# A change to a kernel

A Trainium2 kernel in raw Bass. Each change is traced through the code before it is run; then its result is given, and at the end why.

## The inputs

The reference program's inputs, by name, type and shape:

~~~text
x: float32 [64, 64, 16, 16]
L0_conv_gamma1: float32 [64]
L0_conv_beta1: float32 [64]
L0_conv_w1: float32 [64, 64, 3, 3]
L0_conv_gamma2: float32 [64]
L0_conv_beta2: float32 [64]
L0_conv_w2: float32 [64, 64, 3, 3]
L0_conv_pat: int32 [3, 3]
L0_ffn_router_w: float32 [8, 64]
L0_ffn_w1: float32 [8, 682, 64]
L0_ffn_w2: float32 [8, 64, 682]
L0_ffn_w3: float32 [8, 682, 64]
~~~

## The kernel

This version passes the check below. Parts that the changes do not touch are left out, as marked.

~~~python
from contextlib import ExitStack
import concourse.bass as bass
from concourse import mybir
ALU = mybir.AluOpType
ACT = mybir.ActivationFunctionType
AX = mybir.AxisListType
F32 = mybir.dt.float32
F32R = mybir.dt.float32r
BF16 = mybir.dt.bfloat16
I32 = mybir.dt.int32
ROUND = 1.5 * 2.0 ** 23
LEVELS = 15.0
NOT_CHOSEN = -1e30
def conv_moe_kernel(nc, x, gamma1, beta1, w1, gamma2, beta2, w2, pat, router_w, ew1, ew2, ew3, out):
    N, C, H, W = x.shape
    E, HID, _ = ew1.shape
    HW = H * W
    HALF = N // 2
    S = 512
    IMG = S // HW
    NS = HALF * HW // S
    G = S // 128
    GH = 2 * G
    NP = NS // 2
    GP = 2 * GH
    TOK = N * HW
    TAPS = 9
    ROW = C + 2
    T = 512
    TH = T // 2
    REG = TOK + T
    DUMMY = E * REG
    SNAPS = (4, 6, 8, 10, 12, 14, NS)
    FULL = [(2 * TOK * n // NS - E * (T - 1)) // T // 2 * 2 for n in SNAPS]
    AHEAD = SNAPS[0] + 2
    NF = FULL[-1]
    NH = ((2 * TOK - NF * T) // TH + E - 1 + 1) // 2 * 2
    NT = NF + NH // 2
    NPAD = E * (TH // 128)
    HT = HID // 128
    HR = HID - HT * 128
    KT = HT + 1
    WST = (2 * HT + 1) * 128
    LV = len(SNAPS)
    TAIL3 = 64
    assert NS == 16 and C == 64 and E == 8 and KT == 6 and HR <= 64 and NT % 2 == 0 and NPAD % 4 == 0
# ... lines 47 to 51 left out
    w2sc = nc.dram_tensor("expert_w2", [E * 128, KT * C], F32).ap()
    with ExitStack() as ctx:
        def sb(name, shape, dt=F32):
            return ctx.enter_context(nc.sbuf_tensor(name, shape, dt))
        def sem(name):
            return ctx.enter_context(nc.semaphore(name))
        bank = [ctx.enter_context(nc.psum_tensor(f"bank{i}", [128, 512], F32)) for i in range(8)]
# ... lines 59 to 63 left out
        before = sb("before", [128, 128], BF16)
        ident_bf = sb("ident_bf", [128, 128], BF16)
# ... lines 66 to 75 left out
        xb = sb("x_all", [128, NS * S])
        yb = sb("y_and_rows", [128, NS * GH * ROW])
        rows_all = yb[:, :].rearrange("p (s g r) -> p s g r", s=NS, g=GH)
        cb = sb("conv1_all", [128, NS * S])
        gb = sb("gamma_beta", [128, 4])
        bn = sb("bn_stats", [128, 2, NS, 6])
        mv = sb("bn_mean_var", [128, 2, 2])
        mv2 = sb("bn_moments", [128, 2, 2])
        bt = sb("bn_tmp", [128, 2, 4])
        aff = sb("bn_affine", [128, 2, 2])
        wc = sb("conv_w", [C, 2, C * TAPS])
        wmax = sb("conv_w_max", [C, 2])
# ... lines 88 to 95 stand in the diff
        qpad = [sb(f"quant_padded{u}", [128, IMG, H + 2, W + 2], BF16) for u in range(2)]
        sq = sb("squares", [128, 2, S])
        wide = sb("rstd_wide", [128, GP, C])
        st = sb("stats", [128, 4, GP])
        x1 = [sb(f"x1_{u}", [128, S]) for u in range(2)]
        rows = [sb(f"rows_now{u}", [128, GH * ROW]) for u in range(2)]
        slot_f = sb("slot_f", [128, 2, GP])
        slot_all = sb("slot_all", [128, NS, 2 * GH], I32)
        slot = [sb(f"slot_now{u}", [128, 2 * GH], I32) for u in range(2)]
# ... lines 105 to 109 left out
        lg = sb("logits", [128, NS, GH, E])
        top2 = sb("second_minus_first", [128, NS, GH])
# ... lines 112 to 115 left out
        mm = sb("route_pref", [128, GP])
# ... lines 117 to 120 left out
        bases = sb("base_by_pair", [128, NP, E])
        counts = sb("base_by_level", [128, LV, E])
        gate = sb("gates", [128, 2, NS, GH])
        gsum = sb("gate_sum", [128, NS, GH])
# ... lines 125 to 130 left out
        tmap = sb("tile_map", [1, 4, 128], I32)
        padf = sb("pad_slot_f", [128, TH // 128, E])
        padi = sb("pad_slot", [128, TH // 128, E], I32)
        pads = [sb(f"pad_now{u}", [128, 1], I32) for u in range(2)]
        wr = sb("w13_rows", [128, 2, HT, C])
        wt = sb("w13_tail", [128, C])
        wr2 = sb("w2_rows", [C, HID])
        wsp = sb("w13_split", [128, 2 * HT + 1, 2, C], F32R)
        wstk = sb("w13_stacked", [128, WST], F32R)
        w2s = sb("w2_stacked", [128, KT, C])
        wbuf = [[sb(f"w13_{u}", [128, WST], F32R)[:, :] for u in range(2)]]
        w2buf = [[sb(f"w2_{u}", [128, KT, C])[:, :, :] for u in range(2)]]
        wbuf.append([wsp[:, :, :, :].rearrange("p t d c -> p (t d c)"), wstk[:, :]])
        w2buf.append([yb[:, u * KT * C:(u + 1) * KT * C].rearrange("p (k c) -> p k c", k=KT) for u in range(2)])
        free = [0]
        def carve(*shape):
            n = 1
            for d in shape:
                n *= d
            v = cb[:, free[0]:free[0] + n]
            free[0] += n
            assert free[0] <= NS * S
            if len(shape) == 1:
                return v
            names = "abc"[:len(shape)]
            return v.rearrange(f"p ({' '.join(names)}) -> p {' '.join(names)}",
                               **{names[i]: shape[i] for i in range(1, len(shape))})
# ... lines 158 to 164 stand in the diff
        dest_all = sb("dest_all", [128, NT, 4], I32)
        destc = [sb(f"dest_now{u}", [128, 4], I32) for u in range(2)]
        xT = [[sb(f"xT_{p}_{u}", [128, T], F32R) for u in range(2)] for p in ("hi_lo", "lo_hi")]
        RING = 4
        yk = [[yb[:, (RING * k + v) * GP * C:(RING * k + v + 1) * GP * C] for v in range(RING)] for k in range(2)]
        x_in = [sem(f"x_in{u}") for u in range(2)]
        small_in = sem("small_in")
        gb_in = sem("gamma_beta_in")
        const_p = sem("const_pool")
        const_v = sem("const_vector")
        zero_p = sem("zeroed_pool")
# ... lines 176 to 183 left out
        y_rdy = sem("y_ready")
        x_res = sem("x_plus_y_done")
        staged = sem("rows_staged")
        th_rdy = sem("tanh_ready")
        wm_rdy = sem("wmax_ready")
        wmt_rdy = sem("wmax_turned")
# ... lines 190 to 196 stand in the diff
        agg_rdy = sem("moments_ready")
        pr_rdy = sem("moments_paired")
        bsd_rdy = sem("bn_sd_ready")
        bva_rdy = sem("bn_var_ready")
        aff_rdy = sem("affine_ready")
        y_cen = sem("centred_copied")
        q_rdy = sem("quant_affine_ready")
        qp_rdy = sem("quant_padded_ready")
        cv_rdy = sem("conv_ready")
        c1_rdy = sem("conv1_copied")
        x1_rdy = sem("x1_ready")
        x1_kept = sem("x1_kept")
        rT_rdy = sem("rows_turned")
        lg_rdy = sem("logits_ready")
# ... lines 211 to 239 left out
        xt_rdy = sem("xT_ready")
        xt_sb = sem("xT_copied")
# ... lines 242 to 244 left out
        mul_rdy = sem("hidden_ready")
        w2_rdy = sem("w2_done")
        y_sb = sem("y_copied")
        ro_rdy = sem("rows_out_ready")
        yr_sb = sem("y_rows_ready")
# ... lines 250 to 262 left out
        def stripe(t, s):
            return t[:, bass.ds(s * S, S)]
# ... lines 265 to 279 left out
        def pairs(eng, step):
            step(0, first=True)
            with eng.Fori(1, NP - 2) as p:
                step(p)
            step(NP - 2, last=2)
            step(NP - 1, last=1)
        def tiles(eng, tile):
            tile(0, 0, (0, 0, 0), first=True)
# ... lines 288 to 296 left out
            with eng.Fori(NF // 2, NT // 2 - 1) as pair_:
                j = 2 * pair_
                tile(j, 0, (1, 1, 1))
                tile(j + 1, 1, (1, 1, 1))
# ... lines 301 to 307 stand in the diff
            return bank[6 + b % 2]
        cen_ps, bc_ps, var_ps = [bank[0:2], bank[2:4]], bank[4:6], bank[6:8]
        wmt_ps, wma_ps = bank[5][0:2, 0:C], bank[5][0:C, C:C + 2]
        sqs = [sq[:, :, :], cb[:, 0:2 * S].rearrange("p (u n) -> p u n", u=2)]
        rT_ps, lg_ps, pos_ps = bank[2:4], bank[4][:, 0:GP * E], bank[5][:, 0:(GP + 1) * E]
        fin_ps = [bank[0:2], bank[2:4]]
        def gate_of(k, p):
            return gate[:, k, bass.ds(2 * p, 2), :].rearrange("p a g -> p (a g)").unsqueeze(2).broadcast_to([128, GP, C])
        NSMALL = 2 + 1 + 1
        block = ctx.enter_context(nc.Block())
        @block.sync
        def _(sp):
            for p in range(NP):
                if p >= 2:
                    sp.wait_ge(x_in[p % 2], 32 * (p // 2))
                for h in range(2):
                    sp.dma_start(xb[64 * h:64 * h + 64, 2 * S * p:2 * S * (p + 1)]
                                 .rearrange("c (i p) -> c i p", i=2 * IMG), xv[h, p]).then_inc(x_in[p % 2], 16)
# ... lines 326 to 332 stand in the diff
                    sp.dma_start(gb[64 * h:64 * h + 64, k:k + 1],
                                 v.rearrange("(c a) -> c a", a=1)).then_inc(gb_in, 16)
            sp.wait_ge(const_v, 1)
            sp.dma_start(xs[DUMMY:DUMMY + TH, :].rearrange("(p g) c -> p g c", g=2),
                         pad_rows[:]).then_inc(dummy_out, 16)
            sp.wait_ge(w_zero, 1)
            def weights_in(e):
                for k, w in enumerate((ew1, ew3)):
                    we = w.rearrange("e h c -> e (h c)")
                    sp.dma_start(wr[:, k, :, :].rearrange("p t c -> p (t c)"),
                                 we[bass.ds(e, 1), 0:HT * 128 * C].rearrange("a (p n) -> (a p) n", p=128)
                                 ).then_inc(w_in, 16)
                    sp.dma_start(wt[TAIL3 * k:TAIL3 * k + HR, :],
                                 we[bass.ds(e, 1), HT * 128 * C:HID * C].rearrange("a (p n) -> (a p) n", p=HR)
                                 ).then_inc(w_in, 16)
            def weights2_in(e):
                sp.dma_start(wr2[:], ew2[bass.ds(e, 1), :, :].rearrange("a c h -> (a c) h")).then_inc(w2_in, 16)
            def weights_out(e):
                sp.dma_start(wsc[bass.ds(e * 128, 128), :], wstk[:].bitcast(F32)).then_inc(w_out, 16)
                sp.dma_start(w2sc[bass.ds(e * 128, 128), :], w2s[:].rearrange("p k c -> p (k c)")).then_inc(w_out, 16)
            weights_in(0)
            weights2_in(0)
            with sp.Fori(0, E - 1) as e:
                sp.wait_ge(ws_rdy, 2 * e + 2)
                weights_in(e + 1)
                sp.wait_ge(wt_sb, 4 * e + 4)
                weights2_in(e + 1)
                weights_out(e)
            sp.wait_ge(wt_sb, 4 * E)
            weights_out(E - 1)
            sp.wait_ge(dummy_out, 16)
            sp.wait_ge(tmap_rdy, 1)
            sp.wait_ge(w_out, 32 * E)
            def scattered(stripes):
                for u in range(2):
                    sp.wait_ge(scat[u], 16 * 2 * GH * (stripes // 2))
            def load_rows(j, u, two=0):
                sp.wait_ge(split_rdy, j + 1)
                n = T >> two
                for i in range(1 + two):
                    at = tmap[0:1, two, bass.ds(2 * j - 2 * NF + i if two else j, 1)]
                    src = sp.value_load(at, min_val=0, max_val=DUMMY if two else DUMMY - T)
                    sp.dma_start(xrow[u][:, 2 * i:2 * i + n // 128, :],
                                 xs[bass.ds(src, n), :].rearrange("(p g) c -> p g c", g=n // 128)
                                 ).then_inc(xr_in[i][u], 16)
            def load_weights(j, u, two=0, first=False):
                for i in range(1 + two):
                    at = tmap[0:1, 2 + two, bass.ds(2 * j - 2 * NF + i if two else j, 1)]
                    exp = sp.value_load(at, min_val=0, max_val=(E - 1) * 128)
                    if not first and i == 0:
                        sp.wait_ge(h1_rdy, KT * j - KT)
                    sp.dma_start(wbuf[i][u].bitcast(F32), wsc[bass.ds(exp, 128), :]).then_inc(wt_in[i][u], 16)
                    if not first and i == 0:
                        sp.wait_ge(w2_rdy, KT // 2 * j - KT // 2 + 2)
                    sp.dma_start(w2buf[i][u].rearrange("p k c -> p (k c)"), w2sc[bass.ds(exp, 128), :]
                                 ).then_inc(wt_in[i][u], 16)
            scattered(SNAPS[0])
            for u in range(2):
                load_rows(u, u)
                load_weights(u, u, first=True)
            for u in range(2):
                load_rows(2 + u, u)
            for level in range(LV):
                if level:
                    scattered(SNAPS[level])
                with sp.Fori(FULL[level - 1] // 2 - 1 if level else 1, FULL[level] // 2 - 1) as pair_:
# ... lines 399 to 402 left out
            sp.wait_ge(tmap_rdy, 2)
            for u in range(2):
                sp.wait_ge(pad_out[u], 16 * NPAD // 2)
            for u in range(2):
                load_weights(NF - 2 + u, u)
                load_rows(NF + u, u, two=1)
            with sp.Fori(NF // 2, NT // 2 - 1) as pair_:
                j = 2 * pair_
                for u in range(2):
                    load_weights(j + u, u, two=1)
                    load_rows(j + u + 2, u, two=1)
            for u in range(2):
                load_weights(NT - 2 + u, u, two=1)
            for u in range(2):
                sp.wait_ge(y_out[u], 64 * (NT // 2))
            def results(p, v):
                sp.wait_ge(fin_rdy, 2 * p + 2)
                for k in range(2):
                    sp.dma_start(yk[k][v].rearrange("q (i n) -> q i n", i=2),
                                 yout[bass.ds(p * 4 * S + k * TOK, 4 * S), :]
                                 .rearrange("(i q g) c -> q i (g c)", i=2, g=GH)).then_inc(yk_in[v], 16)
            with sp.Fori(0, NP // RING) as turn:
                for v in range(RING):
                    results(RING * turn + v, v)
            sp.wait_ge(o_out, 32 * NP)
        @block.gpsimd
        def _(pool):
            def made(ins, n=[0]):
                n[0] += 1
                ins.then_inc(p_step, 1)
                pool.wait_ge(p_step, n[0])
            made(nc.gpsimd.memset(ident[:], 0.0))
            made(nc.gpsimd.affine_select(out=ident[:], in_=ident[:], compare_op=ALU.not_equal, fill=1.0,
                                         base=0, pattern=[[-1, 128]], channel_multiplier=1))
            made(nc.gpsimd.tensor_copy(ident_bf[:], ident[:]))
            made(nc.gpsimd.memset(before[:], 1.0))
            made(nc.gpsimd.affine_select(out=before[:], in_=before[:], compare_op=ALU.is_gt, fill=0.0,
                                         base=0, pattern=[[1, 128]], channel_multiplier=-1))
            iota = lambda t, pattern, base, cm: made(nc.gpsimd.iota(t, pattern=pattern, base=base,
# ... lines 442 to 446 left out
            iota(pad_off[:], [[128, TH // 128], [0, E]], 0, 1)
            iota(token0[:], [[2 * S, 2], [1, GH]], 0, GH)
            made(nc.gpsimd.memset(ones_bf[:], 1.0))
            pool.sem_inc(const_p, 1)
# ... lines 451 to 457 stand in the diff
                wait_apart(pool, slot_rdy, s + 1)
                if not isinstance(s, int) or s >= 2:
                    wait_apart(pool, scat[u], (s - u) * 128)
                nc.gpsimd.tensor_copy(rows[u][:], rows_all[:, bass.ds(s, 1)].rearrange("p a g r -> p (a g r)"))
# ... lines 462 to 479 left out
            def scatter_y(j, u):
                wait_apart(pool, yr_sb, j + 3)
# ... lines 482 to 499 left out
            late = NS - AHEAD
# ... lines 501 to 525 left out
            with pool.Fori(0, NP // RING) as turn:
# ... lines 527 to 529 left out
        def _(act):
# ... lines 531 to 533 left out
            act.wait_ge(small_in, 16 * NSMALL)
            nc.scalar.activation(wc[:], wc[:], ACT.Tanh).then_inc(th_rdy, 1)
            def square(p):
                v = p % 2
                for u in range(2):
# ... lines 539 to 543 left out
                    nc.scalar.activation(stripe(yb, s), cen_ps[v][u][:], ACT.Copy).then_inc(y_cen, 1)
# ... lines 545 to 547 left out
            def levels(n):
                if n == 0:
                    act.wait_ge(wrec_rdy, 1)
                    for k in range(2):
                        ins = nc.scalar.activation(wc[:, k, :], wc[:, k, :], ACT.Copy, bias=0.5, scale=wrec[:, k:k + 1])
                elif n == 1:
                    act.wait_ge(wq_rdy, 1)
                    ins = nc.scalar.activation(wc[:], wc[:], ACT.Copy, bias=ROUND, scale=LEVELS)
# ... lines 556 to 577 stand in the diff
                                     bias=aff[:, l, 1:2], scale=aff[:, l, 0:1]).then_inc(q_rdy, 1)
            def keep_conv1(s, u):
                act.wait_ge(cv_rdy, s + 3)
                nc.scalar.activation(stripe(cb, s), conv_ps[u][:], ACT.Copy).then_inc(c1_rdy, 1)
            act.wait_ge(bva_rdy, 1)
            nc.scalar.activation(bt[:, 0, 1:2], bt[:, 0, 0:1], ACT.Sqrt).then_inc(bsd_rdy, 1)
            act.wait_ge(aff_rdy, 1)
            pipelined(act, lambda s, u: affine(0, s, u), keep_conv1, NS)
            act.wait_ge(bva_rdy, 2)
            nc.scalar.activation(bt[:, 1, 1:2], bt[:, 1, 0:1], ACT.Sqrt).then_inc(bsd_rdy, 1)
            act.wait_ge(aff_rdy, 2)
            def squares(p):
                for u in range(2):
                    s = 2 * p + u
                    act.wait_ge(x1_rdy, s + 3)
                    nc.scalar.activation(stripe(xb, s), x1[u][:], ACT.Copy).then_inc(x1_kept, 1)
# ... lines 594 to 596 left out
            def route(p, first=False, last=0):
                act.wait_ge(rsd_rdy, 2 * p + 1)
                nc.scalar.activation(st[:, 1, :], st[:, 0, :], ACT.Sqrt).then_inc(rsd_rdy, 1)
                if not last:
                    for u in range(2):
                        affine(1, 2 * p + 4 + u, u)
                if not first:
                    wait_apart(act, w_out, 32 * p)
                for b in range(3):
                    n = min(512, WST - 512 * b)
                    act.wait_ge(wt_ps, 4 * p + b + 1)
                    nc.scalar.activation(wstk[:, 512 * b:512 * b + n], w_bank(b)[:, 0:n],
                                         ACT.Copy).then_inc(wt_sb, 1)
                act.wait_ge(wt_ps, 4 * p + 4)
                nc.scalar.activation(w2s[:, 0:HT, :].rearrange("p k c -> p (k c)"), w_bank(3)[:, 0:HT * C],
                                     ACT.Copy)
                nc.scalar.activation(w2s[0:HR, HT, :], w_bank(3)[0:HR, HT * C:KT * C],
                                     ACT.Copy).then_inc(wt_sb, 1)
                if last != 1:
# ... lines 616 to 620 left out
            act.wait_ge(ex_go, 1)
            nc.scalar.activation(lg[:], lg[:], ACT.Exp).then_inc(ex_rdy, 1)
            nc.scalar.activation(top2[:], top2[:], ACT.Exp).then_inc(ex_rdy, 1)
            nc.scalar.activation(silu_first[:], half_col[:, 0:1], ACT.Silu)
            def silu(j, k):
# ... lines 626 to 638 stand in the diff
                nc.scalar.activation(ysb[u], y_ps[:], ACT.Copy).then_inc(y_sb, 1)
# ... lines 640 to 659 stand in the diff
                act.wait_ge(o_rdy, 2 * p + 6)
                for h in range(2):
                    act.dma_start(outv[h, bass.ds(p, 1)].rearrange("a c i p -> (a c) i p"),
                                  xb[64 * h:64 * h + 64, bass.ds(2 * S * p, 2 * S)]
                                  .rearrange("c (i p) -> c i p", i=2 * IMG)).then_inc(o_out, 16)
            with act.Fori(0, NP) as p:
                store(p)
        @block.vector
        def _(dve):
# ... lines 669 to 688 left out
            for s_ in (qp_rdy, x1_rdy, split_rdy, yr_sb):
                dve.sem_inc(s_, 2)
            dve.sem_inc(mul_rdy, 3)
            for s_ in (rn_rdy, ch_rdy, y_rdy):
# ... lines 693 to 713 left out
            V.tensor_reduce(wmax[:], wc[:], AX.X, ALU.max, apply_absolute_value=True).then_inc(wm_rdy, 1)
# ... lines 715 to 720 left out
            V.tensor_copy(wmax_spread[:], wmax_row[:].broadcast_to([2, C])).then_inc(wmr_rdy, 1)
# ... lines 722 to 733 left out
            def spread(p):
# ... lines 735 to 738 left out
                V.tensor_copy(wide[:], st[:, 2, :].unsqueeze(2).broadcast_to([128, GP, C])).then_inc(rstd_rdy, 1)
                c.end()
            def norm(p, u):
                s = 2 * p + u
                dve.wait_ge(bc_rdy, s + 3)
                dve.wait_ge(y_cen, s + 1)
                V.tensor_tensor(stripe(yb, s), stripe(yb, s), bc_ps[u][:], ALU.mult).then_inc(y_rdy, 1)
            def stats0(p):
                for u in range(2):
                    s = 2 * p + u
                    dve.wait_ge(y_rdy, s + 2)
                    V.bn_stats(bn[:, 0, s, :], stripe(yb, s))
            variance(0)
            dve.wait_ge(wma_rdy, 1)
            one(V.tensor_scalar(wrec[:], wma_ps, 2.0, None, ALU.mult))
            V.reciprocal(wrec[:], wrec[:]).then_inc(wrec_rdy, 1)
            spread(0)
            for p in range(1, NP):
                variance(p)
                norm(p - 1, 0)
                spread(p)
                norm(p - 1, 1)
                stats0(p - 1)
# ... lines 762 to 777 stand in the diff
            def batch_norm(l, of):
                one(V.bn_aggr(mv[:, l, :], bn[:, l].rearrange("p s n -> p (s n)")))
                V.tensor_copy(mv2[:, l, 0:1], mv[:, l, 0:1])
                V.scalar_tensor_tensor(mv2[:, l, 1:2], mv[:, l, 0:1], mv[:, l, 0:1], mv[:, l, 1:2],
# ... lines 782 to 785 left out
                one(V.tensor_copy(mv[:, l, :], bank[6][:, 0:2]))
# ... lines 787 to 795 left out
                one(V.tensor_scalar(t[:, 2:3], t[:, 2:3], gb[:, 2 * l:2 * l + 1], LEVELS * of, ALU.mult, ALU.mult))
                V.tensor_copy(aff[:, l, 0:1], t[:, 2:3])
                one(V.tensor_tensor(t[:, 3:4], mean, t[:, 2:3], ALU.mult))
                V.scalar_tensor_tensor(aff[:, l, 1:2], gb[:, 2 * l + 1:2 * l + 2], LEVELS, t[:, 3:4],
                                       ALU.mult, ALU.subtract).then_inc(aff_rdy, 1)
            q_chain = chain("vector_quant")
            def quant_round(l, s, u):
                dve.wait_ge(q_rdy, s + l * NS + 1)
                V.tensor_scalar(qt[u][:], qt[u][:], LEVELS, ROUND, ALU.min, ALU.add).then_inc(q_chain.sem, 1)
            def quant_pad(l, s, u):
                dve.wait_ge(q_chain.sem, s + l * NS + 1)
                dve.wait_ge(cv_rdy, s + l * NS + 1)
# ... lines 808 to 814 left out
            def stats1(s, u):
                dve.wait_ge(c1_rdy, s + 3)
                c = b_chain.begin(s, 1)
                c(V.bn_stats(bn[:, 1, bass.ds(s, 1), :].rearrange("p a n -> p (a n)"), stripe(cb, s)))
# ... lines 819 to 821 left out
            pipelined(dve, lambda s, u: quantise(0, s, u),
                      lambda s, u: None if isinstance(s, int) and s == 0 else stats1(s - 1, 1 - u), NS)
            stats1(NS - 1, 1)
            batch_norm(1, 1.0 / (LEVELS * LEVELS))
            r_chain = chain("vector_route")
            def add_conv(p, u):
                s = 2 * p + u
                dve.wait_ge(cv_rdy, s + NS + 3)
                dve.wait_ge(x_res, NS)
                dve.wait_ge(x1_kept, s + 1)
                dve.wait_ge(lg_rdy, p + 1)
                V.scalar_tensor_tensor(x1[u][:], conv_ps[u][:], 1.0 / (LEVELS * LEVELS), stripe(xb, s),
# ... lines 834 to 837 left out
            def route(p, first=False, last=0):
                c = r_chain.begin(p, 21)
                wideof = lambda a, n: a.unsqueeze(2).broadcast_to([128, a.shape[1], n])
# ... lines 841 to 843 left out
                def high():
                    dve.wait_ge(w_in, 64 * p + 64)
                    V.tensor_copy(wsp[:, 0:2 * HT, 0, :], wr_)
                    V.tensor_copy(wsp[:, 2 * HT, 0, :], wt[:]).then_inc(ws_rdy, 1)
                def low(n):
                    def work():
                        dve.wait_ge(ws_rdy, 2 * p + 1)
                        a = slice(4 * n, min(4 * n + 4, 2 * HT))
                        ins = V.tensor_tensor(wsp[:, a, 1, :], wr_[:, a], wsp[:, a, 0, :].bitcast(F32), ALU.subtract)
                        if 4 * n + 4 >= 2 * HT:
                            V.tensor_tensor(wsp[:, 2 * HT, 1, :], wt[:], wsp[:, 2 * HT, 0, :].bitcast(F32), ALU.subtract
                                            ).then_inc(ws_rdy, 1)
                    return work
                def norm_rows(u):
                    def work():
                        rows_s = rows_all[:, bass.ds(2 * p + u, 1)].rearrange("p a g r -> p (a g) r")
                        ins = V.tensor_tensor(rows_s[:, :, 0:C], rT_ps[u][:].rearrange("p (g c) -> p g c", c=C),
# ... lines 861 to 864 left out
                next_conv = [lambda u=u: add_conv(p + 1, u) if last != 1 else None for u in range(2)]
                quant = [lambda f=f, u=u: f(1, 2 * p + 4 + u, u) if not last else None
                         for f in (quant_round, quant_pad) for u in range(2)]
                assert 2 * HT <= 12
# ... lines 869 to 881 left out
                c(V.tensor_reduce(mm[:], rb[:], AX.X, ALU.max), next_conv[1])
                c(V.tensor_tensor(oh[:, 0], rb[:], wideof(mm[:], E), ALU.is_equal),
                  lambda: V.tensor_copy(rows_p[:, :, C + 1], mm[:]))
# ... lines 885 to 889 left out
                c(V.tensor_reduce(mm[:], rb[:], AX.X, ALU.max))
                c(V.tensor_tensor(oh[:, 1], rb[:], wideof(mm[:], E), ALU.is_equal))
# ... lines 892 to 895 left out
                c(V.tensor_tensor(pos[:], pos_ps.rearrange("p (g e) -> p g e", e=E),
                                  base[:].unsqueeze(1).broadcast_to([128, GP + 1, E]), ALU.add))
                c(V.tensor_tensor(rk[:], oh[:], pos[:, 0:GP, :].unsqueeze(1).broadcast_to([128, 2, GP, E]), ALU.mult),
# ... lines 899 to 911 left out
            V.memset(mm[:], 0.0).then_inc(ex_go, 1)
# ... lines 913 to 921 left out
            one(V.tensor_scalar(tmp, cnt, -(T / 2 - 0.5), 1.0 / T, ALU.add, ALU.mult))
# ... lines 923 to 937 left out
            def place(a_, in_t, less_, n_of, start, rows_, reg, exps, col):
# ... lines 939 to 941 left out
                one(V.scalar_tensor_tensor(a_, a_, float(rows_), start, ALU.mult, ALU.add))
# ... lines 943 to 949 left out
            one(V.tensor_scalar(begin, begin, float(T), None, ALU.mult))
            place(flat(a), flat(in_), flat(tmp), flat(tiles_of), flat(begin), T, flat(region[:]),
                  flat(expert_no[:]), 0)
            V.tensor_copy(twide[:, 0, :], tcol[:, 2:3].broadcast_to([128, 128])).then_inc(map_rdy, 1)
            dve.wait_ge(mapT_rdy, 1)
            V.tensor_scalar(expert_of[:, 0, :], bank[5][:, 128:256], -1.0, float(E), ALU.mult, ALU.add)
            V.tensor_copy(tmap[:, 0, :], bank[5][0:1, 0:128])
            V.tensor_scalar(tmap[:, 2, :], bank[5][0:1, 128:256], 128.0, None, ALU.mult).then_inc(tmap_rdy, 1)
            rest, first, nh, ah, inh, less = (th[:, k] for k in range(6))
            one(V.tensor_scalar(first, tmp[:, LV - 1, :], float(NF), 0.0, ALU.add, ALU.max))
            one(V.tensor_tensor(first, first, tiles_of[:, LV - 1, :], ALU.min))
            one(V.scalar_tensor_tensor(first, first, float(T), begin[:, LV - 1, :], ALU.mult, ALU.add))
            one(V.tensor_tensor(rest, cnt[:, LV - 1, :], first, ALU.subtract))
# ... lines 963 to 965 left out
            place(ah, inh, less, nh, first, TH, region[:, 0, :], expert_no[:, 0, :], 1)
            one(V.tensor_scalar(tcol[:, 4:5], tcol[:, 4:5], -float(DUMMY), float(DUMMY), ALU.mult, ALU.add))
            V.tensor_tensor(tcol[:, 1:2], tcol[:, 1:2], tcol[:, 4:5], ALU.add)
            V.tensor_copy(twide[:, 1, :], tcol[:, 3:4].broadcast_to([128, 128])).then_inc(map_rdy, 1)
            dve.wait_ge(mapT_rdy, 2)
            V.tensor_scalar(expert_of[:, 1, :], bank[5][:, 384:512], -1.0, float(E), ALU.mult, ALU.add)
            V.tensor_copy(tmap[:, 1, :], bank[5][0:1, 256:384])
            V.tensor_scalar(tmap[:, 3, :], bank[5][0:1, 384:512], 128.0, None, ALU.mult).then_inc(tmap_rdy, 1)
            d_chain = chain("vector_split")
            def split(j, u, two=0):
                c = d_chain.begin(j, 2)
                dve.wait_ge(xr_in[0][u], (j - u) * 8 + 16)
                if two:
                    dve.wait_ge(xr_in[1][u], (j - NF - u) * 8 + 16)
                if not isinstance(j, int) or j >= 2:
                    dve.wait_ge(xt_rdy, j - 1)
                xr = xrow[u][:, :, 0:C]
                n = 4 >> two
                for i in range(1 + two):
                    at = bass.ds(2 * j - 2 * NF + i if two else j, 1)
                    ins = V.tensor_scalar(second[u][:, n * i:n * i + n], xrow[u][:, n * i:n * i + n, C + 1],
                                          expert_of[:, two, at], float(TOK), ALU.not_equal, ALU.mult)
# ... lines 988 to 993 left out
            def hidden(j, u, k):
                n = KT * j + k
                m = 128 if k < HT else HR
                dve.wait_ge(silu_rdy, n + 1)
                if k < HT:
                    dve.wait_ge(h3_rdy, HT * j + k + 1)
# ... lines 1000 to 1007 stand in the diff
                    dve.wait_ge(y_out[u], (j - u) * 32)
                V.tensor_copy(destc[u][:], dest_all[:, bass.ds(j, 1), :].rearrange("p a g -> p (a g)"))
# ... lines 1010 to 1028 stand in the diff
            dve.wait_ge(ex_rdy, 2)
            one(V.tensor_reduce(gsum[:], lg[:], AX.X, ALU.add))
            one(V.reciprocal(g0, gsum[:]))
            one(V.tensor_tensor(g1, top2[:], g0, ALU.mult))
            one(V.scalar_tensor_tensor(gsum[:], g0, 1e-9, g1, ALU.add, ALU.add))
            one(V.reciprocal(gsum[:], gsum[:]))
            for k in range(2):
                ins = V.tensor_tensor(gate[:, k], gate[:, k], gsum[:], ALU.mult)
# ... lines 1037 to 1042 left out
            def add(p, v):
                for u in range(2):
                    s = 2 * p + u
                    dve.wait_ge(fin_rdy, s + 9)
                    V.tensor_tensor(stripe(xb, s), stripe(xb, s), fin_ps[v % 2][u][:], ALU.add).then_inc(o_rdy, 1)
# ... lines 1048 to 1051 left out
            with dve.Fori(0, NP // RING) as turn:
# ... lines 1053 to 1059 left out
        def _(pe):
            mm = nc.tensor.matmul
            pe.sem_inc(fin_rdy, 8)
            for s_ in (bc_rdy, cv_rdy, w2_rdy, ro_rdy):
# ... lines 1064 to 1068 left out
            def centred(p):
                for u in range(2):
# ... lines 1071 to 1074 left out
                    mm(cen_ps[p % 2][u][:], centre[:], stripe(xb, s), start=True, stop=True).then_inc(cen_rdy, 1)
            def var(p):
                pe.wait_ge(sq_rdy, 2 * p + 2)
                for g in range(2 * G):
                    ins = mm(var_ps[p % 2][:, 2 * g:2 * g + 2],
# ... lines 1080 to 1082 left out
            def spread(p):
                pe.wait_ge(rstd_rdy, p + 1)
                for u in range(2):
                    if p >= 1:
                        pe.wait_ge(y_rdy, 2 * p + u)
                    for g in range(G):
                        ins = nc.tensor.transpose(bc_ps[u][:, 128 * g:128 * g + 128],
                                                  wide[:].rearrange("p g c -> p (g c)")[:, S * u + 128 * g:S * u + 128 * g + 128],
                                                  ident[:])
                    ins.then_inc(bc_rdy, 1)
            centred(0)
            centred(1)
            pe.wait_ge(wm_rdy, 1)
            mm(wmt_ps, wmax[:], ident[0:C, 0:C], start=True, stop=True).then_inc(wmt_rdy, 1)
# ... lines 1097 to 1119 stand in the diff
            def conv(l, s, u):
                pe.wait_ge(qp_rdy, s + l * NS + 3)
                if l == 0:
                    pe.wait_ge(c1_rdy, s + 1)
                else:
                    pe.wait_ge(x1_rdy, s + 1)
                for t in range(TAPS):
                    ky, kx = divmod(t, 3)
                    ins = mm(conv_ps[u][:], wblk[:, l, t, :], qpad[u][:, :, ky:ky + H, kx:kx + W],
                             start=t == 0, stop=t == TAPS - 1)
                ins.then_inc(cv_rdy, 1)
            pair_up(0)
            pipelined(pe, lambda s, u: conv(0, s, u), lambda s, u: None, NS)
            pair_up(1)
            pe.wait_ge(rwt_rdy, 1)
            def turn_rows(p):
                pe.wait_ge(rn_rdy, p + 1)
                for u in range(2):
                    pe.wait_ge(x1_rdy, 2 * p + u + 3)
                    for g in range(G):
                        ins = mm(rT_ps[u][:, 128 * g:128 * g + 128], x1[u][:, 128 * g:128 * g + 128],
                                 centre[:], start=True, stop=True)
                    ins.then_inc(rT_rdy, 1)
                for u in range(2):
                    for g in range(G):
                        ins = mm(lg_ps[:, 16 * (G * u + g):16 * (G * u + g) + 16], x1[u][:, 128 * g:128 * g + 128],
# ... lines 1146 to 1150 left out
            def stack_weights(p):
                pe.wait_ge(ws_rdy, 2 * p + 2)
                for b in range(3):
                    if b == 2:
                        pe.wait_ge(wt_sb, 4 * p + 1)
                    for t in range(4 * b, min(4 * b + 4, 2 * HT + 1)):
# ... lines 1157 to 1161 left out
                w2v = wr2[:, 0:HT * 128].rearrange("c (p t) -> c t p", t=HT)
                for t in range(HT):
                    nc.tensor.transpose(w_bank(3)[:, C * t:C * t + C], w2v[:, t, :], ident[0:C, 0:C])
                nc.tensor.transpose(w_bank(3)[0:HR, C * HT:C * KT], wr2[:, HT * 128:HID],
                                    ident[0:C, 0:C]).then_inc(wt_ps, 1)
            def route(p, first=False, last=0):
                stack_weights(p)
                if last != 1:
                    turn_rows(p + 1)
                pe.wait_ge(ch_rdy, p + 2)
                mm(pos_ps, before[:], chosen[:].rearrange("p g e -> p (g e)"), start=True, stop=False)
                for g in range(GP):
                    n = GP - g
                    ins = mm(pos_ps[:, E * (g + 1):E * (GP + 1)].rearrange("p (g e) -> p g e", e=E), ones_bf[:],
                             chosen[:, g, :].unsqueeze(1).broadcast_to([128, n, E]), start=False, stop=g == GP - 1)
                ins.then_inc(pos_rdy, 1)
                if not last:
# ... lines 1179 to 1183 left out
            for i in range(2):
                pe.wait_ge(map_rdy, i + 1)
                mm(bank[5][0:1, 256 * i:256 * i + 128], tcol[:, i:i + 1], ident[:], start=True, stop=True)
                mm(bank[5][:, 256 * i + 128:256 * i + 256], twide[:, i, :], ident[:], start=True, stop=True
                   ).then_inc(mapT_rdy, 1)
# ... lines 1189 to 1195 stand in the diff
                ins.then_inc(xt_rdy, 1)
            def up(j, u, k, two=0):
                n = KT * j + k
                if k == 0:
                    pe.wait_ge(wt_in[0][u], (j - u) * 16 + 32)
                    if two:
                        pe.wait_ge(wt_in[1][u], (j - NF - u) * 16 + 32)
                    pe.wait_ge(xt_sb, j + 1)
                pe.wait_ge(mul_rdy, n + 1)
                if k < HT:
                    parts = ((h1_ps, k, h1_rdy), (h3_ps, HT + k, h3_rdy))
                else:
                    parts = ((h1_ps, 2 * HT, h1_rdy),)
                for ps, c, rdy in parts:
                    for i in range(1 + two):
                        rows_ = slice(TH * i, TH * i + (T >> two))
                        for p in range(2):
                            ins = mm(ps[k % 3][:, rows_], wbuf[i][u][:, 128 * c:128 * c + 128], xT[p][u][:, rows_],
                                     start=p == 0, stop=p == 1)
                    ins.then_inc(rdy, 1)
            def down(j, u, k, two=0):
                if k == 0:
                    pe.wait_ge(y_sb, j + 1)
                wait_apart(pe, mul_rdy, KT * j + k + 5)
# ... lines 1220 to 1234 stand in the diff
                    ins = nc.tensor.transpose(turn_ps[:, 128 * g:128 * g + 128], ysb[u][:, 128 * g:128 * g + 128],
# ... lines 1236 to 1258 stand in the diff
                pe.wait_ge(g1_rdy, p + 1)
                pe.wait_ge(o_rdy, 2 * p + 2)
                for u in range(2):
                    for g in range(G):
                        ins = nc.tensor.transpose(fin_ps[v % 2][u][:, 128 * g:128 * g + 128],
                                                  yk[0][v][:, S * u + 128 * g:S * u + 128 * g + 128], ident[:])
                    ins.then_inc(fin_rdy, 1)
            with pe.Fori(0, NP // RING) as turn_:
# ... lines 1267 to 1286 left out
~~~

## The check

Each version is built for the chip and then run in the instruction-level simulator with its race detector on. The run must end, and the outputs must be finite and agree with the reference within bounds. A version can fail by a data race, a semaphore race, a deadlock, NaN or inf, wrong values, a read of memory that it has not written, or a refusal by the build. The simulator fills memory that was never written with NaN and refuses most reads of bytes that still belong to an earlier tile.

## Change 1, to the kernel above

~~~diff
--- before.py
+++ after.py
@@ -88,8 +88,8 @@
         wmax_row = sb("conv_w_max_row", [2, 1])
         wmax_spread = sb("conv_w_max_spread", [2, C])
         wrec = sb("conv_w_rec", [C, 2])
-        patf = sb("pat_f", [128, TAPS])
-        pati = sb("pat_i", [128, TAPS], I32)
+        patf = sb("pat_f", [C, TAPS])
+        pati = sb("pat_i", [C, TAPS], I32)
         wdup = sb("conv_w_dup", [C, 2, TAPS, 2, C], BF16)
         wblk = sb("conv_w_blocks", [128, 2, TAPS, 128], BF16)
         qt = [sb(f"quant_tmp{u}", [128, S]) for u in range(2)]
@@ -158,7 +158,7 @@
         xrow = [carve(4, ROW) for u in range(2)]
         hl = [carve(4, 2, C) for u in range(2)]
         sbuf = [carve(T) for u in range(3)]
-        hbuf = [carve(T) for u in range(4)]
+        hbuf = [carve(T) for k in range(HT)] + [wide[:].rearrange("p g c -> p (g c)")[:, 0:T]]
         second = [carve(4) for u in range(2)]
         ysb = [carve(T) for u in range(2)]
         yrow = [carve(4, C) for u in range(2)]
@@ -190,7 +190,7 @@
         wmr_rdy = sem("wmax_row_ready")
         wma_rdy = sem("wmax_all_ready")
         wrec_rdy = sem("wmax_reciprocal_ready")
-        pat_rdy = sem("pat_ready")
+        wmask_rdy = sem("conv_w_masked")
         wq_rdy = sem("conv_w_levels")
         wT_rdy = sem("conv_w_turned")
         wb_rdy = sem("conv_w_blocks_ready")
@@ -301,7 +301,7 @@
             tile(NT - 2, 0, (1, 1, 1), last=2)
             tile(NT - 1, 1, (1, 1, 1), last=1)
         conv_ps = [bank[0], bank[1]]
-        w_bf = bank[6][:, :].bitcast(BF16)
+        w_bf = [bank[6 + k][:, 128:512].bitcast(BF16)[:, 0:TAPS * C] for k in range(2)]
         h1_ps, h3_ps, y_ps = bank[0:3], bank[3:6], bank[6]
         turn_ps = bank[7]
         def w_bank(b):
@@ -326,7 +326,7 @@
                 if p == 1:
                     for k, w in enumerate((w1, w2)):
                         sp.dma_start(wc[:, k, :], w.rearrange("o i a b -> o (i a b)")).then_inc(small_in, 16)
-                    sp.dma_start(pati[:], pat.rearrange("a b -> (a b)").partition_broadcast(128)).then_inc(small_in, 16)
+                    sp.dma_start(pati[:], pat.rearrange("a b -> (a b)").partition_broadcast(C)).then_inc(small_in, 16)
                     sp.dma_start(rw[:], router_w).then_inc(small_in, 16)
             for k, v in enumerate((gamma1, beta1, gamma2, beta2)):
                 for h in range(2):
@@ -451,7 +451,13 @@
             for t in (chosen, rwt, wblk, *qpad):
                 ins = nc.gpsimd.memset(t[:], 0.0)
             ins.then_inc(zero_p, 1)
-            pool.wait_ge(y_rdy, NS + 1)
+            pool.wait_ge(small_in, 16 * NSMALL)
+            made(nc.gpsimd.tensor_copy(patf[:], pati[:]))
+            pool.wait_ge(wq_rdy, 4)
+            wv = wc[:].rearrange("o k (i t) -> o (k i) t", t=TAPS)
+            nc.gpsimd.tensor_tensor(wv, wv, patf[:].unsqueeze(1).broadcast_to([C, 2 * C, TAPS]),
+                                    ALU.mult).then_inc(wmask_rdy, 1)
+            pool.wait_ge(aff_rdy, 1)
             with pool.Fori(0, NS) as s:
                 nc.gpsimd.tensor_tensor(stripe(xb, s), stripe(xb, s), stripe(yb, s), ALU.add).then_inc(x_res, 1)
             def stage(s, u):
@@ -556,22 +562,32 @@
                 elif n == 2:
                     act.wait_ge(wq_rdy, 2)
                     ins = nc.scalar.activation(wc[:], wc[:], ACT.Copy, bias=-ROUND)
+                elif n == 3:
+                    act.wait_ge(wq_rdy, 3)
+                    ins = nc.scalar.activation(wc[:], wc[:], ACT.Copy, bias=-LEVELS, scale=2.0)
                 else:
-                    act.wait_ge(wq_rdy, 3)
-                    for k in range(2):
-                        for d in range(2):
-                            ins = nc.scalar.activation(wdup[:, k, :, d, :],
-                                                       wc[:, k, :].rearrange("o (i t) -> o t i", t=TAPS),
-                                                       ACT.Copy, bias=-LEVELS, scale=2.0)
+                    k = n - 4
+                    act.wait_ge(wmask_rdy, 1)
+                    for d in range(2):
+                        ins = nc.scalar.activation(wdup[:, k, :, d, :],
+                                                   wc[:, k, :].rearrange("o (i t) -> o t i", t=TAPS), ACT.Copy)
                 ins.then_inc(wq_rdy, 1)
+            def blocks(k):
+                act.wait_ge(wT_rdy, k + 1)
+                turned = w_bf[k].rearrange("p (t c) -> p t c", t=TAPS)
+                nc.scalar.activation(wblk[0:64, k, :, 0:64], turned[0:64], ACT.Copy)
+                nc.scalar.activation(wblk[64:128, k, :, 64:128], turned[64:128], ACT.Copy).then_inc(wb_rdy, 1)
             square(0)
             square(1)
             for p in range(NP):
                 sd(p)
                 if p + 2 < NP:
                     square(p + 2)
-                if p < 4:
+                if p < 6:
                     levels(p)
+            act.wait_ge(zero_p, 1)
+            blocks(0)
+            blocks(1)
             def affine(l, s, u):
                 act.wait_ge(qp_rdy, s + l * NS + 1)
                 nc.scalar.activation(qt[u][:], stripe(cb if l else yb, s), ACT.Relu,
@@ -626,13 +642,11 @@
                 m = 128 if k < HT else HR
                 act.wait_ge(h1_rdy, KT * j + k + 1)
                 nc.scalar.activation(sbuf[k % 3][0:m, :], h1_ps[k % 3][0:m, :], ACT.Silu).then_inc(silu_rdy, 1)
-            def copy_xT(j, u, part):
-                if part == 0:
-                    act.wait_ge(xt_rdy, j + 1)
-                    nc.scalar.activation(xT[0][u][:], turn_ps[:], ACT.Copy)
-                    nc.scalar.activation(xT[1][u][0:C, :], turn_ps[C:2 * C, :], ACT.Copy)
-                else:
-                    nc.scalar.activation(xT[1][u][C:2 * C, :], turn_ps[0:C, :], ACT.Copy).then_inc(xt_sb, 1)
+            def copy_xT(j, u):
+                act.wait_ge(xt_rdy, j + 1)
+                nc.scalar.activation(xT[0][u][:], turn_ps[:], ACT.Copy)
+                nc.scalar.activation(xT[1][u][0:C, :], turn_ps[C:2 * C, :], ACT.Copy)
+                nc.scalar.activation(xT[1][u][C:2 * C, :], turn_ps[0:C, :], ACT.Copy).then_inc(xt_sb, 1)
             def copy_y(j, u):
                 act.wait_ge(w2_rdy, KT // 2 * j + KT // 2 + 2)
                 act.wait_ge(ro_rdy, j + 1)
@@ -640,20 +654,11 @@
             def tile(j, u, two, first=False, last=0):
                 if not first:
                     copy_y(j - 1, 1 - u)
-                if last != 1:
-                    copy_xT(j + 1, 1 - u, 0)
-                silu(j, 2)
-                if last != 1:
-                    copy_xT(j + 1, 1 - u, 1)
-                for k in range(3, KT):
+                for k in range(KT):
                     silu(j, k)
                 if last != 1:
-                    silu(j + 1, 0)
-                    silu(j + 1, 1)
-            copy_xT(0, 0, 0)
-            copy_xT(0, 0, 1)
-            silu(0, 0)
-            silu(0, 1)
+                    copy_xT(j + 1, 1 - u)
+            copy_xT(0, 0)
             tiles(act, tile)
             copy_y(NT - 1, 1)
             def store(p):
@@ -762,16 +767,8 @@
             norm(NP - 1, 0)
             norm(NP - 1, 1)
             stats0(NP - 1)
-            V.tensor_copy(patf[:], pati[:]).then_inc(pat_rdy, 1)
+            V.memset(hbuf[HT], 0.0)
             dve.wait_ge(zero_p, 1)
-            for k in range(2):
-                dve.wait_ge(wT_rdy, k + 1)
-                turned = w_bf[:, 0:TAPS * C].rearrange("p (t c) -> p t c", t=TAPS)
-                masked = lambda h: V.tensor_tensor(wblk[h:h + C, k, :, h:h + C], turned[h:h + C],
-                                                   patf[h:h + C].unsqueeze(2).broadcast_to([C, TAPS, C]), ALU.mult)
-                dve.wait_ge(pat_rdy, 1)
-                masked(0)
-                masked(C).then_inc(wb_rdy, 1)
             dve.wait_ge(rT2, 1)
             V.tensor_copy(rwt[0:64, 0:E], bank[7][0:64, 0:E])
             V.tensor_copy(rwt[64:128, E:2 * E], bank[7][64:128, 0:E]).then_inc(rwt_rdy, 1)
@@ -1000,8 +997,8 @@
                     h3 = h3_ps[k % 3][:]
                 else:
                     h3 = h1_ps[k % 3][TAIL3:TAIL3 + HR, :]
-                dve.wait_ge(w2_rdy, KT // 2 * j + k // 2 + 1)
-                V.tensor_tensor(hbuf[(2 * u + k) % 4][0:m, :], sbuf[k % 3][0:m, :], h3, ALU.mult).then_inc(mul_rdy, 1)
+                dve.wait_ge(w2_rdy, KT // 2 * j + k // 2)
+                V.tensor_tensor(hbuf[k][0:m, :], sbuf[k % 3][0:m, :], h3, ALU.mult).then_inc(mul_rdy, 1)
             def rows_out(j, u):
                 dve.wait_ge(ro_rdy, j + 3)
                 if not isinstance(j, int) or j >= 2:
@@ -1010,19 +1007,14 @@
                 V.tensor_reduce(yrow[u], turn_ps[:].rearrange("p (g h c) -> p g c h", g=4, h=2), AX.X, ALU.add
                                 ).then_inc(yr_sb, 1)
             def tile(j, u, two, first=False, last=0):
+                for k in range(KT):
+                    hidden(j, u, k)
+                    if k == 1 and not first:
+                        rows_out(j - 1, 1 - u)
                 if not last:
                     split(j + 2, u, two[2])
-                for k in range(2, KT):
-                    hidden(j, u, k)
-                    if k == 4 and not first:
-                        rows_out(j - 1, 1 - u)
-                if last != 1:
-                    hidden(j + 1, 1 - u, 0)
-                    hidden(j + 1, 1 - u, 1)
             split(0, 0)
             split(1, 1)
-            hidden(0, 0, 0)
-            hidden(0, 0, 1)
             tiles(dve, tile)
             rows_out(NT - 1, 1)
             g0, g1 = gate[:, 0], gate[:, 1]
@@ -1097,23 +1089,23 @@
             var(0)
             pe.wait_ge(wmr_rdy, 1)
             mm(wma_ps, wmax_spread[:], ident[0:2, 0:2], start=True, stop=True).then_inc(wma_rdy, 1)
+            def turn_conv_weights(k):
+                pe.wait_ge(wq_rdy, k + 5)
+                for t in range(TAPS):
+                    ins = nc.tensor.transpose(w_bf[k][:, C * t:C * t + C],
+                                              wdup[:, k, t, :, :].rearrange("o d i -> o (d i)"), ident_bf[0:C, 0:C])
+                ins.then_inc(wT_rdy, 1)
             for p in range(NP):
                 if p + 2 < NP:
                     centred(p + 2)
                 if p + 1 < NP:
                     var(p + 1)
                 spread(p)
-            pe.wait_ge(wq_rdy, 4)
-            for k in range(2):
-                if k:
-                    pe.wait_ge(wb_rdy, k)
-                for t in range(TAPS):
-                    ins = nc.tensor.transpose(w_bf[:, C * t:C * t + C],
-                                              wdup[:, k, t, :, :].rearrange("o d i -> o (d i)"), ident_bf[0:C, 0:C])
-                ins.then_inc(wT_rdy, 1)
+                if p >= NP - 2:
+                    turn_conv_weights(p - NP + 2)
+            pe.wait_ge(wb_rdy, 2)
             pe.wait_ge(rr_rdy, 1)
             nc.tensor.transpose(bank[7][:, 0:E], rwc[:].rearrange("e d c -> e (d c)"), ident[0:E, 0:E]).then_inc(rT2, 1)
-            pe.wait_ge(wb_rdy, 2)
             def pair_up(l):
                 pe.wait_ge(agg_rdy, l + 1)
                 mm(bank[6][:, 0:2], pair[:], mv2[:, l, :], start=True, stop=True).then_inc(pr_rdy, 1)
@@ -1189,7 +1181,7 @@
             def turn(j, u, first=False):
                 pe.wait_ge(split_rdy, j + 3)
                 if not first:
-                    pe.wait_ge(yr_sb, j)
+                    pe.wait_ge(yr_sb, j + 1)
                 for g in range(4):
                     ins = nc.tensor.transpose(turn_ps[:, 128 * g:128 * g + 128],
                                               hl[u][:, g, :, :].rearrange("p d c -> p (d c)"), ident[:])
@@ -1220,15 +1212,14 @@
                 for e in range(1 + two):
                     rows_ = slice(TH * e, TH * e + (T >> two))
                     for i in range(k, k + 2):
-                        m = 128 if i < HT else HR
                         h = 64 * (i % 2)
-                        ins = mm(y_ps[h:h + 64, rows_], w2buf[e][u][0:m, i, :], hbuf[(2 * u + i) % 4][0:m, rows_],
+                        ins = mm(y_ps[h:h + 64, rows_], w2buf[e][u][:, i, :], hbuf[i][:, rows_],
                                  start=i < 2 and e == 0, stop=i >= KT - 2 and e == two)
                 ins.then_inc(w2_rdy, 1)
             def rows_out(j, u, last=False):
                 pe.wait_ge(y_sb, j + 2)
                 if not last:
-                    pe.wait_ge(xt_sb, j + 3)
+                    pe.wait_ge(xt_sb, j + 2)
                 else:
                     pe.wait_ge(yr_sb, j + 2)
                 for g in range(4):
@@ -1236,23 +1227,15 @@
                                               ident[:])
                 ins.then_inc(ro_rdy, 1)
             def tile(j, u, two, first=False, last=0):
+                for k in range(KT):
+                    up(j, u, k, two[0])
+                    if k == 2 and not first:
+                        rows_out(j - 1, 1 - u)
                 if last != 1:
                     turn(j + 1, 1 - u, first)
-                up(j, u, 2, two[0])
-                up(j, u, 3, two[0])
-                down(j, u, 0, two[0])
-                up(j, u, 4, two[0])
-                if not first:
-                    rows_out(j - 1, 1 - u, last == 1)
-                up(j, u, 5, two[0])
-                down(j, u, 2, two[0])
-                if last != 1:
-                    up(j + 1, 1 - u, 0, two[1])
-                    up(j + 1, 1 - u, 1, two[1])
-                down(j, u, 4, two[0])
+                for k in range(0, KT, 2):
+                    down(j, u, k, two[0])
             turn(0, 0, True)
-            up(0, 0, 0)
-            up(0, 0, 1)
             tiles(pe, tile)
             rows_out(NT - 1, 1, True)
             def turn_back(p, v):
~~~

### Trace

1. Hunks in order.
- `patf`, `pati` shrink to `[C, TAPS]`; the `pati` DMA broadcasts to 64 partitions.
- `hbuf` becomes HT carved slices of `cb` plus a view of `wide`.
- `pat_rdy` is replaced by `wmask_rdy`.
- `w_bf` becomes two bf16 views, of banks 6 and 7, from fp32 column 128.
- Pool: copies `patf`, masks `wc`, and gates the `xb += yb` loop on `aff_rdy` instead of `y_rdy`.
- ACT: `levels` grows to six steps; new `blocks(k)` writes `wblk`; `copy_xT` merges; `tile` is reordered.
- DVE: masking block removed, `V.memset(hbuf[HT], 0.0)` added; `hidden` uses `hbuf[k]` with a lower `w2_rdy` wait; `tile` reordered.
- PE: `turn_conv_weights(k)` inside the stats loop; new counts in `turn` and `rows_out`; `down` contracts over 128 rows; `tile` reordered.

2. Shapes. `KT == 6` gives HT = 5; G = 4, GH = 8, GP = 16, NP = 8, ROW = 66. Carving per partition: `xrow` 528, `hl` 1024, `sbuf` 1536, `hbuf` 2560, `second` 8, `ysb` 1024, `yrow` 512, total 7192, under `NS * S` = 8192. `wide` holds 1024 columns, so `0:T` fits. `w_bf[k]` has 768 bf16 slots and uses 576, starting at byte 512; each transpose writes 64 elements from an aligned word.

3. `wq_rdy` chain. `levels(0..3)` bring it to 4. Pool waits for 4, multiplies `wc`, raises `wmask_rdy`. `levels(4)` and `levels(5)` wait on `wmask_rdy` and give 5 and 6, which `pe.wait_ge(wq_rdy, k + 5)` matches. `patf` is covered by the wait inside `made`. Pool's operands are all SBUF. Pool waits only on `small_in` and `wq_rdy` beforehand, so no cycle forms.

4. Banks 6 and 7 are also `var_ps`. Can the weight transposes collide with a reader of `var_ps`? At p = 6 the PE order is `var(7)` into bank 7, `spread(6)`, then `turn_conv_weights(0)` into bank 6. `spread(6)` waits `rstd_rdy >= 7`, raised by DVE's `spread(6)`, which DVE issues after `variance(6)`. At p = 7, `spread(7)` waits `rstd_rdy >= 8` before bank 7 is written. The bodies of `variance` and `sd` are left out. `pe.wait_ge(wb_rdy, 2)` now stands before the `rwc` transpose into bank 7 and before `pair_up`, so ACT's reads of both banks have finished. `blocks` follows `act.wait_ge(zero_p, 1)`, ordering it after the memset of `wblk`.

5. Removed DVE block. It takes the waits on `wT_rdy` and `pat_rdy` with it. Did the `patf` copy need `small_in`? That wait now sits on Pool. `dve.wait_ge(rT2, 1)` remains and covers the bank 7 read.

6. `V.memset(hbuf[HT], 0.0)` writes `wide[:, 0:512]`. Who read those bytes last? PE's `spread(7)`, u = 0, which raises `bc_rdy`; `norm(7, 0)` waits `bc_rdy >= 17` (2 initial plus stripe 14's increment) before the memset issues. Whether rows `HR:128` of `wide` are written again later is not fully visible: lines 861 to 864 and 869 to 881 are left out.

7. Pool gate. `aff_rdy >= 1` comes at the end of `batch_norm(0)`, after `stats0` waited `y_rdy >= s + 2` for every stripe through 15, that is 17 = NS + 1. The new wait implies the old one.

8. `down` over 128 rows. For i = 5 the stationary operand is now `w2buf[e][u][:, 5, :]`, partitions 0 to 127. Before, it was `0:HR`. The moving rows `HR:128` of `hbuf[5]` are zero from step 6. Are the matching weight rows written? `w2buf` is loaded whole from `w2sc`, which `weights_out` fills from `w2s[:]` whole. ACT writes `w2s[:, 0:HT, :]` and `w2s[0:HR, HT, :]` only, so `w2s[HR:128, HT, :]` has no writer among the ACT lines. If unwritten it holds NaN, and a read of it fails the check.

9. Testing that. `sp.wait_ge(w_zero, 1)` stands before the weight DMAs, so some engine zeroes a weight buffer first; lines 669 to 688 are left out. The printed lines show one gap that needs it: `wt[TAIL3 * k:TAIL3 * k + HR, :]` leaves rows between the tails, and DVE reads `wt[:]` whole. They also show `weights_out` reading `w2s[:]` whole, pad rows included. The check counts a read of unwritten memory and NaN on the way as failures, and that DMA is unchanged in a version that passes, which points to those rows being initialised. The writer itself is not printed, so this rests on the check's terms.

10. Initial counts for the expert phase. Printed: `split_rdy` 2, `yr_sb` 2, `mul_rdy` 3. From `copy_y(0)` waiting `w2_rdy >= 5` after three `down` calls, `w2_rdy` starts at 2; from DVE `rows_out(0)` waiting `ro_rdy >= 3`, that starts at 2; from `down(0,0,0)` waiting `y_sb >= 1` and `rows_out(0)` waiting 2, `y_sb` starts at 1.

11. `turn_ps` (bank 7), tile by tile. Prologue: `turn(0)`, ACT `copy_xT(0)`, `xt_sb` = 1. Tile 0: `up(0,0)` waits `xt_sb >= 1`, then `turn(1)` with `first` set writes the bank after that read. ACT copies it after six `silu`, `xt_sb` = 2. Tile 1: PE `rows_out(0)` waits `xt_sb >= 2` and `y_sb >= 2`, both met; DVE reduces after `ro_rdy >= 3`, `yr_sb` = 3. `turn(2)` waits `yr_sb >= 3`: exact. Middle tile j: `turn(j+1)` needs j + 2, reached after DVE `rows_out(j-1)`. Last tile: `rows_out(NT-2)` needs `xt_sb >= NT`, the final count. The epilogue needs `yr_sb >= NT + 1`, reached after `rows_out(NT-2)`.

12. Cycle test. In tile 1 DVE runs `hidden(1,0)`, `hidden(1,1)`, then blocks on PE's `rows_out(0)`, issued after `up(1,2)`. With n = 8, `up` waits `mul_rdy >= 9`, six products past the initial 3, all from tile 0. PE proceeds. `up(1,3)` needs 10, `hidden(1,0)`, done. `turn(j+1)` needs `split(j+1)`, issued at the end of DVE's tile j − 1. `split(j+2)` waits `xt_rdy >= j + 1`, long met. SP's `h1_rdy` and `w2_rdy` waits depend on tile j − 2 only.

13. `hbuf[k]` reuse. `hidden(j, k)` overwrites what `down(j-1, k//2)` read; that `down` completes at `w2_rdy` = 2 + 3(j−1) + k//2 + 1 = 3j + k//2, the new wait exactly. For j = 1, k = 0 this is 3; for k = 5 it is 5. `down` waits `mul_rdy >= 6j + k + 5`, meaning `hidden(j, k+1)` done.

14. Other buffers. `xT[u]` rewritten by `copy_xT(j+1)` waits `xt_rdy`, raised by a transpose issued after all `up(j-1)`; the Trainium skill's "PSUM — Partial Sum Buffer" states matmuls start and complete in program order. `y_ps`: `down(j,0)` waits `y_sb >= j + 1`, `copy_y(j-1)` done. `ysb[u]`: `copy_y(j)` waits `ro_rdy >= j + 1`, `rows_out(j-2)` done. `sbuf[k % 3]` is ordered through `h1_rdy` behind the `mul_rdy` wait.

15. Weighing. Every reordered count resolves exactly, so no certain deadlock or race appears. The riskiest new access is `w2buf[e][u][:, i, :]` at i = 5 against the zeroed `hbuf[5]`; `V.memset(hbuf[HT], 0.0)` closes the moving side, and the stationary side leans on `sp.wait_ge(w_zero, 1)` and step 9. Were those rows unwritten, reading them would fail the check. The forecast is a pass.

Verdict before the run: it passes the check (chance of passing: 66 in 100).

### Result

The version failed with a data race.

~~~text
RaceCondition: Single-core race (core 0)
READ(bn_stats) without proper synchronization with prior op WRITE(bn_stats) which is DVE instruction #114, but this READ is only synchronized with DVE instructions through #113.
Prior Instruction I-3463 : DVE BNStats wait:S[y_ready]>=16 out=[dt.float32@bn_stats_set+84:[[192, 128], [1, 6]]] in=[dt.float32@y_and_rows_set+7168:[[8448, 128], [1, 512]]] 
Current Instruction I-3472 : DVE BNStatsAggregate wait:S[gamma_beta_in]>=128 out=[dt.float32@bn_mean_var_set:[[4, 128], [1, 2]]] in=[dt.float32@bn_stats_set:[[192, 128], [1, 96]]]  update:S[vector_straight]++1
~~~

## Trying a fix

`BNStatsAggregate` in `batch_norm(0)` reads all 96 columns of `bn[:, 0]`. The prior write, DVE #114, is `bn_stats` of stripe 14: offset 84 is 14 * 6, and `y_ready` >= 16 is `s + 2`. Stripe 15 waits for 17, raised by `norm(7, 1)`, likely #113, so neither of the last two `bn_stats` is waited for. Before the change, `V.tensor_copy(patf[:], pati[:])` followed them and raised `pat_rdy`, and DVE waited for it. Removing that pair together with the masking block set off the race; the new `V.memset(hbuf[HT], 0.0)` raises nothing, and the `rT2` and `zero_p` waits count no later DVE work. Awaiting a DVE completion after `stats0(NP - 1)` before the aggregate would order them. Wrapping the memset in `one` supplies it, restores the old shape and needs no new semaphore.

~~~diff
--- before.py
+++ after.py
@@ -768,5 +768,5 @@
             norm(NP - 1, 1)
             stats0(NP - 1)
-            V.memset(hbuf[HT], 0.0)
+            one(V.memset(hbuf[HT], 0.0))
             dve.wait_ge(zero_p, 1)
             dve.wait_ge(rT2, 1)
~~~

The memset follows both last `bn_stats` on DVE, so awaiting its completion orders them before the aggregate, as `pat_rdy` did. Its operands are already free, so no cycle can form. `one` is used earlier in the same block; its body is left out, and it likely increments `vector_straight` and waits with a running count. The main risk is a second fault hidden so far, in the reordered expert tiles, the reuse of `wide` or the pad rows of `w2s`. Chance of passing: 77 in 100.

The patched version passed the check.

The run confirms that one awaited DVE completion after `stats0(NP - 1)` ends the race, and that no second fault was hidden behind it; the patched version was not run on a chip. The patch adds a true completion wait, so it cures the fault. The body of `one` is left out, so its wait was inferred, as the forecast says.

## Why change 1 failed

The rule enforced comes from the message: a read needs proper synchronization with the prior write, even when both are DVE instructions. Before the change DVE's wait on its own `pat_rdy` gave it, and so did the second `wT_rdy` wait and the `rT2` wait, which PE answered only after `wb_rdy` counted the first masking. In the changed version `wb_rdy` is raised by ACT, so the `rT2` wait that remains no longer gives it.

The Trainium skill's "VectorE: DVE Perf Modes" measured stale reads between consecutive DVE ops and says one intervening DVE op removed them. Here the memset and two `rwt` copies intervene, so likely only the checker objects; on a chip, not run.

The trace in hindsight. Step 5 left the gap: "It takes the waits on `wT_rdy` and `pat_rdy` with it. Did the `patf` copy need `small_in`?" It treated `pat_rdy` as guarding `patf` alone, and never asked what else a DVE wait on a DVE increment ordered. The diff already showed the incrementing copy directly after `stats0(NP - 1)`, and the kernel showed `stats0` without `then_inc`. `stats1` wraps its `bn_stats` in `b_chain`, a contrast also printed. No step visited `bn`. Step 7 used `stats0` only for its `y_rdy` waits, which precede the writes and do not confirm them. Step 15 carried the gap into the forecast: it concluded "no certain deadlock or race appears" from the reordered counts alone, while the race lay in a removed wait.

The carving total of 7192 and the counts in steps 10 to 13 recount correctly. The possible faults of steps 6, 8 and 9 rest on accesses that the patched version keeps, so they did not fail the check.

To carry over. When a raw Bass change removes a block in which an engine waits on a semaphore that it incremented itself, or on another engine's answer to such an increment, list every earlier write on that engine without an increment and check what now orders it before its next reader on the same engine.
